# A change to a kernel

A Trainium2 kernel in Tile. Each change is traced through the code before it is run; then its result is given, and at the end why.

## The inputs

From the reference program:

~~~python
kernel_name = 'mk_adj_resnorm_d4_adj_512_1c36ef'
~~~

The reference program's inputs, by name, type and shape:

~~~text
x: float32 [128, 128, 512]
adj: float32 [128, 128]
L0_gnn_b: float32 [128]
L1_gnn_W: float32 [512, 512]
L1_gnn_a: float32 [1024, 1]
L1_gnn_beta: float32 [1]
L2_gnn_weight: float32 [512, 512]
L2_gnn_bias: float32 [512]
L3_gnn_Wq: float32 [512, 512]
L3_gnn_bq: float32 [512]
L3_gnn_Wk: float32 [512, 512]
L3_gnn_bk: float32 [512]
L3_gnn_Wv: float32 [512, 512]
L3_gnn_bv: float32 [512]
~~~

## The kernel

This version passes the check below. Lines that stand in the diff are not repeated here, as marked.

~~~python
# ... lines 1 to 3 stand in the diff
from concourse import mybir
from concourse.masks import make_identity
from concourse._compat import with_exitstack
F32 = mybir.dt.float32
AF = mybir.ActivationFunctionType
ALU = mybir.AluOpType
AX = mybir.AxisListType
P = 128
EPS = 1e-5
# ... lines 13 to 18 stand in the diff
    tc: tile.TileContext,
    x: bass.AP,
    adj: bass.AP,
    b0: bass.AP,
    w1: bass.AP,
    a1: bass.AP,
    beta: bass.AP,
    w2: bass.AP,
    bias2: bass.AP,
    wq: bass.AP,
    bq: bass.AP,
    wk: bass.AP,
    bk: bass.AP,
    wv: bass.AP,
    bv: bass.AP,
# ... lines 34 to 79 stand in the diff
        return t
    def load_row(v, name):
        t = const.tile([P, C], F32, tag=name, name=name)
        nc.gpsimd.dma_start(out=t, in_=v.partition_broadcast(P))
        return t
    def load_col(v, n, name):
# ... lines 86 to 105 stand in the diff
    nc.vector.memset(nhalf, -0.5)
    va_bufs = []
    for i in range(NV):
        t = const.tile([P, H, HD + 1], F32, tag=f"va{i}", name=f"va{i}")
# ... lines 110 to 311 stand in the diff
                ps[:, h % 2, f, :],
                qT4[g][r : r + HD, f, j * P : (j + 1) * P],
                kT4[g][r : r + HD, f, j * P : (j + 1) * P],
# ... lines 315 to 370 stand in the diff
]
_OUTS = [((128, 128, 512), "float32")]
def kernel(**inputs):
    import numpy as _np
    import concourse.bacc as _bacc
    import concourse.tile as _tile
    from concourse import mybir as _mybir
    from concourse.bass_utils import run_bass_kernel_spmd as _run
    nc = _bacc.Bacc("TRN2", target_bir_lowering=False, num_devices=1)
    arrays, args = {}, []
    for name in _INS:
        a = _np.ascontiguousarray(inputs[name])
        arrays[f"in_{name}_dram"] = a
        args.append(nc.dram_tensor(f"in_{name}_dram", a.shape, _mybir.dt.from_np(a.dtype), kind="ExternalInput").ap())
    for i, (shape, dtype) in enumerate(_OUTS):
        dt = _mybir.dt.from_np(_np.dtype(dtype))
        args.append(nc.dram_tensor(f"out_{i}_dram", shape, dt, kind="ExternalOutput").ap())
    with _tile.TileContext(nc) as tc:
        kernel_body(tc, *args)
    r = _run(nc, [arrays], core_ids=[0])
    got = tuple(r.results[0][f"out_{i}_dram"] for i in range(len(_OUTS)))
    return got[0]
~~~

## The check

Each version is built for the chip and then run in the instruction-level simulator with its race detector on. The run must end, and the outputs must be finite and agree with the reference within bounds. A version can fail by a data race, a semaphore race, a deadlock, NaN or inf, wrong values, a read of memory that it has not written, or a refusal by the build. The simulator fills memory that was never written with NaN and refuses most reads of bytes that still belong to an earlier tile. Tile gives a tile its slot at its first write; tiles of one tag take their slots in the order in which the code first writes them, while other ready work may be reordered; a deadlock over slots is found when the kernel is built.

## Change 1, to the kernel above

~~~diff
--- before.py
+++ after.py
@@ -1,3 +1,4 @@
+import heapq
 from contextlib import ExitStack
 import concourse.bass as bass
 import concourse.tile as tile
@@ -13,6 +14,96 @@
 ALPHA = 0.2
 NEG = -1000000000.0
 GB = 4
+HOP = 0.15
+class Plan:
+    def __init__(self, bufs):
+        self.heap, self.count = [], 0
+        self.engine = {}
+        self.left = dict(bufs)
+        self.parked = {tag: [] for tag in bufs}
+        self.marks, self.waiting = {}, {}
+        self.end = 0.0
+    def at(self, time, item):
+        heapq.heappush(self.heap, (time, self.count, item))
+        self.count += 1
+    def mark(self, key):
+        self.marks[key] = self.end
+        for gen, ready in self.waiting.pop(key, ()):
+            self.at(max(ready, self.end), gen)
+    def give(self, tag):
+        self.at(self.end, tag)
+    def resume(self, gen, ready):
+        while True:
+            try:
+                want = next(gen)
+            except StopIteration:
+                return
+            if want[0] == "mark":
+                if want[1] in self.marks:
+                    ready = max(ready, self.marks[want[1]])
+                    continue
+                self.waiting.setdefault(want[1], []).append((gen, ready))
+                return
+            if isinstance(want, str):
+                if self.left[want]:
+                    self.left[want] -= 1
+                    continue
+                self.parked[want].append((gen, ready))
+                return
+            self.at(ready, (gen, want))
+            return
+    def events(self, until):
+        while self.heap and self.heap[0][0] <= until:
+            time, _, item = heapq.heappop(self.heap)
+            if isinstance(item, str):
+                self.left[item] += 1
+                if self.parked[item]:
+                    self.left[item] -= 1
+                    gen, ready = self.parked[item].pop(0)
+                    self.end = max(ready, time)
+                    self.resume(gen, self.end)
+                continue
+            if not isinstance(item, tuple):
+                self.end = time
+                self.resume(item, time)
+                continue
+            gen, (engine, us, landing) = item
+            start = max(time, self.engine.get(engine, 0.0))
+            self.engine[engine] = start + us
+            self.end = start + us + landing + HOP
+            self.resume(gen, self.end)
+    def run(self, steps, total):
+        nxt = {name: 0 for name in steps}
+        now = 0.0
+        while any(nxt[name] < total[name] for name in steps):
+            self.events(now)
+            best, later = None, []
+            for name, (place, cost, waits, bufs, fn) in steps.items():
+                b = nxt[name]
+                if b >= total[name]:
+                    continue
+                marks = [self.marks.get(key) for key in waits(b)]
+                if any(m is None for m in marks) or any(self.left[t] < n for t, n in bufs(b).items()):
+                    continue
+                if marks and max(marks) > now:
+                    later.append(max(marks))
+                elif best is None or place(b) < best[0]:
+                    best = (place(b), name, b)
+            if best is None:
+                if self.heap:
+                    later.append(self.heap[0][0])
+                now = min(later)
+                continue
+            _, name, b = best
+            place, cost, waits, bufs, fn = steps[name]
+            nxt[name] += 1
+            for tag, n in bufs(b).items():
+                self.left[tag] -= n
+            now += cost
+            self.end = now + HOP
+            gen = fn(b)
+            self.resume(gen, self.end)
+        self.events(float("inf"))
 @with_exitstack
 def kernel_body(
     ctx: ExitStack,
@@ -34,46 +125,56 @@
     out: bass.AP,
 ):
     nc = tc.nc
+    ctx.enter_context(tc.manual_schedule())
     B, N, C = x.shape
     NCC = C // P
     H, HD = 8, 64
     QS = HD ** -0.5
-    NV = 6
-    const = ctx.enter_context(tc.tile_pool(name="const", bufs=1))
-    p_mm = ctx.enter_context(tc.tile_pool(name="p_mm", bufs=4, space=bass.MemoryType.PSUM))
-    p_tr = ctx.enter_context(tc.tile_pool(name="p_tr", bufs=2, space=bass.MemoryType.PSUM))
-    p_sc = ctx.enter_context(tc.tile_pool(name="p_sc", bufs=1, space=bass.MemoryType.PSUM))
-    xin = ctx.enter_context(tc.tile_pool(name="xin", bufs=3))
-    xs = ctx.enter_context(tc.tile_pool(name="xs", bufs=2))
-    xl = ctx.enter_context(tc.tile_pool(name="xl", bufs=10))
-    hbm = ctx.enter_context(tc.tile_pool(name="hbm", bufs=3, space=bass.MemoryType.DRAM))
-    turned = ctx.enter_context(tc.tile_pool(name="turned", bufs=2))
     Q = 32
     NQ = P // Q
-    def mm_tile(name):
-        return p_mm.tile([P, 512], F32, tag="mm", name=name)
-    def turn(src, dst, n, name):
-        d = hbm.tile([NQ, Q, NQ, n * Q], F32, tag=f"turn{n}", name=f"turn_hbm_{name}")
-        for a in range(NQ):
-            nc.sync.dma_start(
-                out=d[:, :, a, :].rearrange("b c x -> c b x"),
-                in_=src[a * Q : (a + 1) * Q].rearrange("p b n r -> p b (n r)"),
-            )
-        def land():
-            t = turned.tile([P, NQ, n, Q], F32, tag=f"turn{n}", name=f"turn_{name}")
-            nc.sync.dma_start(out=t.rearrange("p a n r -> p (a n r)"), in_=d.rearrange("b c a x -> (b c) (a x)"))
-            nc.vector.transpose(dst.rearrange("p n (a c) -> p a n c", a=NQ), t)
-        return land
-    def tr_tile(name):
-        return p_tr.tile([P, 512], F32, tag="tr", name=name)
+    EARLY, LATE = GB, 2
+    sb_bufs = {
+        "x0": 3, "x1": 3, "x2": 2, "x2b": 2, "x3": 2, "x3b": 10, "xp": 3, "junk": 1,
+        "s2_bc": 2, "e": 2, "pe": 2, "att": 1, "attT": 2, "zT": 1, "yT": 1, "elu_r": 1,
+        "xT4": 2, "qT4": 2, "kT4": 2, "sm": 1, "pr": 1, "pT": 2, "o": 1,
+        "turn1": 2, "turn4": 2, "turn8": 2,
+    }
+    ps_bufs = {"mm": 4, "tr": 2, "sc": 1}
+    hbm_bufs = {"s2_hbm": 3, "turn_hbm1": 3, "turn_hbm4": 3, "turn_hbm8": 3}
+    NV = 4
+    const = ctx.enter_context(tc.tile_pool(name="const", bufs=1))
+    psum = ctx.enter_context(tc.tile_pool(name="psum", bufs=1, space=bass.MemoryType.PSUM))
+    hbm = ctx.enter_context(tc.tile_pool(name="hbm", bufs=1, space=bass.MemoryType.DRAM))
+    sb = ctx.enter_context(tc.tile_pool(name="sb", bufs=1))
+    small = ctx.enter_context(tc.tile_pool(name="small", bufs=8))
+    plan = Plan({**sb_bufs, **ps_bufs, **hbm_bufs, "va": NV})
+    def ps_tile(tag, name):
+        shape = [P, 2, H // 2, P] if tag == "sc" else [P, 512]
+        return psum.tile(shape, F32, tag=tag, name=name, bufs=ps_bufs[tag])
+    def sb_tile(tag, shape, name):
+        return sb.tile(shape, F32, tag=tag, name=name, bufs=sb_bufs[tag])
+    def get(tag, shape, name):
+        yield tag
+        return sb_tile(tag, shape, name)
+    def get_hbm(tag, shape, name):
+        yield tag
+        return hbm.tile(shape, F32, tag=tag, name=name, bufs=hbm_bufs[tag])
+    def dve(us):
+        return ("DVE", us, 0.0)
+    def act(us):
+        return ("ACT", us, 0.0)
+    def pool(us):
+        return ("POOL", us, 0.0)
+    def sp(us, landing):
+        return ("SP", us, landing)
+    adj_sb = const.tile([P, P], F32, tag="adj", name="adj_sb")
+    nc.sync.dma_start(out=adj_sb, in_=adj)
     x0 = {}
     def load_x(b):
-        x0[b] = xin.tile([P, C], F32, tag="x0", name=f"x0_{b}")
+        x0[b] = yield from get("x0", [P, C], f"x0_{b}")
+        yield sp(0.35, 2.5 if b > 2 else 7.0)
         nc.sync.dma_start(out=x0[b], in_=x[b])
-    adj_sb = const.tile([P, P], F32, tag="adj", name="adj_sb")
-    nc.sync.dma_start(out=adj_sb, in_=adj)
-    for b in range(3):
-        load_x(b)
+        plan.mark(("x0", b))
     def load_w(w, name):
         t = const.tile([P, NCC, C], F32, tag=name, name=name)
         nc.scalar.dma_start(out=t, in_=w.rearrange("(c p) f -> p c f", p=P))
@@ -86,20 +187,27 @@
         t = const.tile([P, n], F32, tag=name, name=name)
         nc.gpsimd.dma_start(out=t, in_=v.rearrange("(c p) -> p c", p=P))
         return t
+    a_flat = a1.rearrange("f o -> (f o)")
+    a_bc = []
+    for i in range(2):
+        t = sb_tile("xp", [P, C], f"a_bc{i}")
+        nc.gpsimd.dma_start(out=t, in_=a_flat[i * C : (i + 1) * C].partition_broadcast(P))
+        a_bc.append(t)
+        plan.left["xp"] -= 1
+    b0_col = load_col(b0, 1, "b0_col")
     w1_sb = load_w(w1, "w1_sb")
+    ident = const.tile([P, P], F32, tag="ident", name="ident")
+    make_identity(nc, ident)
+    beta_col = const.tile([P, 1], F32, tag="beta", name="beta_col")
+    nc.gpsimd.dma_start(out=beta_col, in_=beta.partition_broadcast(P))
     w2_sb = load_w(w2, "w2_sb")
     wv_sb = load_w(wv, "wv_sb")
     wq_sb = load_w(wq, "wq_sb")
     wk_sb = load_w(wk, "wk_sb")
     bias2_bc = load_row(bias2, "bias2_bc")
     bv_bc = load_row(bv, "bv_bc")
-    b0_col = load_col(b0, 1, "b0_col")
     bq_col = load_col(bq, NCC, "bq_col")
     bk_col = load_col(bk, NCC, "bk_col")
-    beta_col = const.tile([P, 1], F32, tag="beta", name="beta_col")
-    nc.gpsimd.dma_start(out=beta_col, in_=beta.partition_broadcast(P))
-    ident = const.tile([P, P], F32, tag="ident", name="ident")
-    make_identity(nc, ident)
     ones = const.tile([P, P], F32, tag="ones", name="ones")
     nc.vector.memset(ones, 1.0)
     nhalf = const.tile([P, 1], F32, tag="nhalf", name="nhalf")
@@ -110,202 +218,320 @@
         nc.vector.memset(t, 1.0)
         va_bufs.append(t)
     adjT = const.tile([P, P], F32, tag="adjT", name="adjT")
-    ps = tr_tile("ps_adjT")
+    ps = ps_tile("tr", "ps_adjT")
     nc.tensor.transpose(ps[:, :P], adj_sb, ident)
     nc.vector.tensor_copy(adjT, ps[:, :P])
     mask = const.tile([P, P], F32, tag="mask", name="mask")
     nc.vector.tensor_scalar(mask, adj_sb, 0.0, NEG, ALU.is_equal, ALU.mult)
     mask_bc = mask.unsqueeze(1).to_broadcast([P, H, P])
     beta_id = const.tile([P, P], F32, tag="beta_id", name="beta_id")
-    nc.vector.tensor_scalar(beta_id, ident, beta_col, None, ALU.mult)
     bq_s = const.tile([P, NCC], F32, tag="bq_s", name="bq_s")
-    nc.vector.tensor_scalar(bq_s, bq_col, QS, None, ALU.mult)
     wa_bc = [const.tile([P, C], F32, tag=f"wa_bc{i}", name=f"wa_bc{i}") for i in range(2)]
-    with tc.tile_pool(name="setup", bufs=2) as setup:
-        a_flat = a1.rearrange("f o -> (f o)")
-        for i in range(2):
-            a_bc = setup.tile([P, C], F32, tag="a_bc", name=f"a_bc{i}")
-            nc.gpsimd.dma_start(out=a_bc, in_=a_flat[i * C : (i + 1) * C].partition_broadcast(P))
-            ps = mm_tile(f"ps_wa{i}")
+    plan.engine["DVE"] = 7.0
+    def w1_a():
+        yield sp(0.0, 9.0)
+        for i in (1, 0):
+            yield "mm"
+            ps = ps_tile("mm", f"ps_wa{i}")
             for c in range(NCC):
-                junk = setup.tile([P, C], F32, tag="junk", name=f"wa_junk{i}_{c}")
-                col = setup.tile([P, 1], F32, tag="col", name=f"wa_col{i}_{c}")
+                junk = yield from get("junk", [P, C], f"wa_junk{i}_{c}")
+                dg = yield from get("att", [P, P], f"wa_diag{i}_{c}")
+                yield dve(1.1)
+                col = small.tile([P, 1], F32, tag="col", name=f"wa_col{i}_{c}")
                 nc.vector.scalar_tensor_tensor(
-                    junk, w1_sb[:, c, :], 1.0, a_bc, ALU.mult, ALU.mult, accum_out=col
+                    junk, w1_sb[:, c, :], 1.0, a_bc[i], ALU.mult, ALU.mult, accum_out=col
                 )
-                dg = setup.tile([P, P], F32, tag="diag", name=f"wa_diag{i}_{c}")
                 nc.vector.tensor_scalar(dg, ident, col, None, ALU.mult)
                 nc.tensor.matmul(ps[:, c * P : (c + 1) * P], ones, dg, start=True, stop=True)
+                plan.give("junk")
+                plan.give("att")
+            plan.give("xp")
+            yield ("PE", 0.5, 0.0)
+            yield dve(0.7)
             nc.vector.tensor_copy(wa_bc[i], ps)
-    work = ctx.enter_context(tc.tile_pool(name="work", bufs=2))
-    grp = ctx.enter_context(tc.tile_pool(name="grp", bufs=2))
-    small = ctx.enter_context(tc.tile_pool(name="small", bufs=4))
+            plan.give("mm")
+            plan.mark(("wa", i))
+        yield dve(0.5)
+        nc.vector.tensor_scalar(bq_s, bq_col, QS, None, ALU.mult)
+        nc.vector.tensor_scalar(beta_id, ident, beta_col, None, ALU.mult)
+        plan.mark("beta_id")
     st = [dict() for _ in range(B)]
     def layernorm(src, dst, name, on_act=True):
+        yield dve(0.86)
         stats = small.tile([P, 6], F32, tag="stats", name=f"stats_{name}")
         nc.vector.bn_stats(stats, src)
         mv = small.tile([P, 2], F32, tag="mv", name=f"mv_{name}")
         nc.vector.bn_aggr(mv, stats)
+        yield pool(0.8 if not on_act else 1.1)
         ve = small.tile([P, 1], F32, tag="ve", name=f"ve_{name}")
         nc.gpsimd.tensor_scalar(ve, mv[:, 1:2], EPS, None, ALU.add)
         rstd = small.tile([P, 1], F32, tag="rstd", name=f"rstd_{name}")
         nc.gpsimd.tensor_tensor(rstd, ve, nhalf, ALU.pow)
         if not on_act:
+            yield dve(0.55)
             nc.vector.tensor_scalar(dst, src, mv[:, 0:1], rstd, ALU.subtract, ALU.mult)
             return
         nmr = small.tile([P, 1], F32, tag="nmr", name=f"nmr_{name}")
         nc.gpsimd.tensor_scalar(nmr, mv[:, 0:1], rstd, -1.0, ALU.mult, ALU.mult)
+        yield act(0.82)
         nc.scalar.activation(dst, src, AF.Identity, bias=nmr, scale=rstd)
+        plan.give("xp")
+    def turn(src, tag, dst, n, name):
+        d = yield from get_hbm(f"turn_hbm{n}", [NQ, Q, NQ, n * Q], f"turn_hbm_{name}")
+        yield sp(1.4, {1: 4.5, 4: 3.5, 8: 3.0}[n])
+        for a in range(NQ):
+            nc.sync.dma_start(
+                out=d[:, :, a, :].rearrange("b c x -> c b x"),
+                in_=src[a * Q : (a + 1) * Q].rearrange("p b n r -> p b (n r)"),
+            )
+        plan.give(tag)
+        t = yield from get(f"turn{n}", [P, NQ, n, Q], f"turn_{name}")
+        yield sp(0.4, {1: 2.5, 4: 3.0, 8: 5.5}[n])
+        nc.sync.dma_start(out=t.rearrange("p a n r -> p (a n r)"), in_=d.rearrange("b c a x -> (b c) (a x)"))
+        plan.give(f"turn_hbm{n}")
+        yield dve({1: 0.3, 4: 0.7, 8: 1.25}[n])
+        nc.vector.transpose(dst.rearrange("p n (a c) -> p a n c", a=NQ), t)
+        plan.give(f"turn{n}")
     def l0(b):
         s = st[b]
+        x1 = sb_tile("x1", [P, C], f"x1_{b}")
         xin_b = x0.pop(b)
-        ps = mm_tile(f"psA_{b}")
+        ps = ps_tile("mm", f"psA_{b}")
         nc.tensor.matmul(ps, adjT, xin_b, start=True, stop=True)
+        yield dve(0.9)
         mx = small.tile([P, 1], F32, tag="mx0", name=f"mx0_{b}")
         nc.vector.tensor_reduce(mx, ps, AX.X, ALU.max)
         rl = small.tile([P, 1], F32, tag="rl", name=f"rl_{b}")
         nc.vector.tensor_scalar(rl, mx, b0_col, 0.0, ALU.add, ALU.max)
-        xp = work.tile([P, C], F32, tag="xp", name=f"xp0_{b}", bufs=3)
+        plan.give("mm")
+        xp = yield from get("xp", [P, C], f"xp0_{b}")
+        yield act(0.72)
         nc.scalar.activation(xp, xin_b, AF.Identity, bias=rl)
-        x1 = xs.tile([P, C], F32, tag="x1", name=f"x1_{b}", bufs=3)
-        layernorm(xp, x1, f"0_{b}")
+        plan.give("x0")
+        if b + 3 < B:
+            plan.at(plan.end, load_x(b + 3))
+        yield from layernorm(xp, x1, f"0_{b}")
         s["x1"] = x1
         cols = []
-        for i in range(2):
-            junk = work.tile([P, C], F32, tag="junk", name=f"junk{i}_{b}", bufs=1)
+        for i in (1, 0):
+            yield ("mark", ("wa", i))
+            junk = yield from get("junk", [P, C], f"junk{i}_{b}")
+            yield dve(0.78)
             col = small.tile([P, 1], F32, tag=f"s{i}", name=f"s{i}_{b}")
             nc.vector.scalar_tensor_tensor(
                 junk, x1, 1.0, wa_bc[i], ALU.mult, ALU.mult, accum_out=col
             )
+            plan.give("junk")
             cols.append(col)
-        s["s1"] = cols[0]
-        d = hbm.tile([P, 1], F32, tag="s2", name=f"s2_hbm_{b}")
-        nc.sync.dma_start(out=d, in_=cols[1])
-        s["s2_hbm"] = d
-    def l0_land(b):
-        s = st[b]
-        s2 = work.tile([P, P], F32, tag="s2_bc", name=f"s2_bc_{b}")
-        nc.sync.dma_start(out=s2, in_=s.pop("s2_hbm").rearrange("p o -> (p o)").partition_broadcast(P))
-        s["s2"] = s2
-    def l1_att(b):
-        s = st[b]
-        e = work.tile([P, P], F32, tag="e", name=f"e_{b}")
-        t = work.tile([P, P], F32, tag="e_t", name=f"e_t_{b}", bufs=1)
-        nc.vector.tensor_scalar(t, s.pop("s2"), s.pop("s1"), None, ALU.add)
-        nc.vector.scalar_tensor_tensor(e, t, ALPHA, t, ALU.mult, ALU.max)
+            if i and b < EARLY:
+                dg = yield from get("s2_bc", [P, P], f"diag_{b}")
+                yield dve(0.3)
+                nc.vector.tensor_scalar(dg, ident, col, None, ALU.mult)
+                s["diag"] = dg
+                plan.mark(("diag", b))
+        s2, s["s1"] = cols
+        if b < EARLY:
+            plan.mark(("s1", b))
+            return
+        d = yield from get_hbm("s2_hbm", [P, 1], f"s2_hbm_{b}")
+        yield sp(0.35, 7.5)
+        nc.sync.dma_start(out=d, in_=s2)
+        s2_bc = yield from get("s2_bc", [P, P], f"s2_bc_{b}")
+        yield sp(0.35, 4.0)
+        nc.sync.dma_start(out=s2_bc, in_=d.rearrange("p o -> (p o)").partition_broadcast(P))
+        plan.give("s2_hbm")
+        yield from attention(b, s2_bc, "s2_bc")
+    def l1_s2(b):
+        ps = ps_tile("tr", f"ps_s2_{b}")
+        nc.tensor.matmul(ps[:, :P], ones, st[b].pop("diag"), start=True, stop=True)
+        plan.give("s2_bc")
+        yield from attention(b, ps[:, :P], "tr")
+    def attention(b, s2_bc, tag):
+        s = st[b]
+        e = yield from get("e", [P, P], f"e_{b}")
+        yield dve(1.25)
+        nc.vector.tensor_scalar(e, s2_bc, s.pop("s1"), None, ALU.add)
+        plan.give(tag)
+        nc.vector.scalar_tensor_tensor(e, e, ALPHA, e, ALU.mult, ALU.max)
         nc.vector.tensor_tensor(e, e, adj_sb, ALU.mult)
         nm = small.tile([P, 1], F32, tag="nm1", name=f"nm1_{b}")
         nc.vector.tensor_reduce(nm, e, AX.X, ALU.max, negate=True)
-        pe = work.tile([P, P], F32, tag="pe", name=f"pe_{b}")
+        pe = yield from get("pe", [P, P], f"pe_{b}")
+        yield act(0.6)
         den = small.tile([P, 1], F32, tag="den1", name=f"den1_{b}")
         nc.scalar.activation(pe, e, AF.Exp, bias=nm, accum_out=den)
+        plan.give("e")
+        yield ("mark", "beta_id")
+        att = yield from get("att", [P, P], f"att_{b}")
+        yield dve(0.5)
         rd = small.tile([P, 1], F32, tag="rd1", name=f"rd1_{b}")
         nc.vector.reciprocal(rd, den)
-        att = work.tile([P, P], F32, tag="att", name=f"att_{b}", bufs=1)
         nc.vector.scalar_tensor_tensor(att, pe, rd, beta_id, ALU.mult, ALU.add)
-        attT = work.tile([P, 1, P], F32, tag="attT", name=f"attT_{b}")
-        s["attT_land"] = turn(att.rearrange("p (b n c) -> p b n c", b=NQ, n=1), attT, 1, f"att_{b}")
-        s["attT"] = attT
+        plan.give("pe")
+        if b < EARLY:
+            s["att"] = att
+            plan.mark(("att", b))
+            return
+        s["attT"] = yield from get("attT", [P, 1, P], f"attT_{b}")
+        yield from turn(att.rearrange("p (b n c) -> p b n c", b=NQ, n=1), "att", s["attT"], 1, f"att_{b}")
+        plan.mark(("attT", b))
     def l1_attT(b):
-        st[b].pop("attT_land")()
+        ps = ps_tile("tr", f"ps_attT_{b}")
+        nc.tensor.transpose(ps[:, :P], st[b].pop("att"), ident)
+        plan.give("att")
+        attT = yield from get("attT", [P, 1, P], f"attT_{b}")
+        yield act(0.25)
+        nc.scalar.copy(attT[:, 0, :], ps[:, :P])
+        plan.give("tr")
+        st[b]["attT"] = attT
+        plan.mark(("attT", b))
     def l1_zT(b):
         s = st[b]
         attT = s.pop("attT")[:, 0, :]
-        ps = tr_tile(f"ps_zT_{b}")
+        ps = ps_tile("tr", f"ps_zT_{b}")
         for c in range(NCC):
             nc.tensor.matmul(
                 ps[:, c * P : (c + 1) * P], s["x1"][:, c * P : (c + 1) * P], attT, start=True, stop=True
             )
-        zT = work.tile([P, C], F32, tag="zT", name=f"zT_{b}", bufs=1)
+        plan.give("attT")
+        zT = yield from get("zT", [P, C], f"zT_{b}")
+        yield act(0.6)
         nc.scalar.copy(zT, ps)
+        plan.give("tr")
         s["zT"] = zT
+        plan.mark(("zT", b))
+    def product(name, lhsT, rhs):
+        ps = ps_tile("mm", f"ps_{name}")
+        for c in range(NCC):
+            nc.tensor.matmul(ps, lhsT(c), rhs(c), start=(c == 0), stop=(c == NCC - 1))
+        return ps
     def l1_out(b):
         s = st[b]
         zT = s.pop("zT")
-        ps = mm_tile(f"ps_z_{b}")
-        for c in range(NCC):
-            nc.tensor.matmul(
-                ps, zT[:, c * P : (c + 1) * P], w1_sb[:, c, :], start=(c == 0), stop=(c == NCC - 1)
-            )
-        r = work.tile([P, C], F32, tag="elu_r", name=f"elu_r_{b}", bufs=1)
+        ps = product(f"z_{b}", lambda c: zT[:, c * P : (c + 1) * P], lambda c: w1_sb[:, c, :])
+        plan.give("zT")
+        r = yield from get("elu_r", [P, C], f"elu_r_{b}")
+        yield act(1.22)
         nc.scalar.activation(r, ps, AF.Relu, scale=-1.0)
         nc.scalar.activation(r, r, AF.Exp, scale=-1.0)
-        xp = work.tile([P, C], F32, tag="xp", name=f"xp1_{b}", bufs=3)
+        xp = yield from get("xp", [P, C], f"xp1_{b}")
+        yield dve(1.4)
         nc.vector.scalar_tensor_tensor(xp, ps, 0.0, s.pop("x1"), ALU.max, ALU.add)
+        plan.give("mm")
         nc.vector.scalar_tensor_tensor(xp, r, -1.0, xp, ALU.add, ALU.add)
-        x2 = xs.tile([P, C], F32, tag="x2", name=f"x2_{b}")
-        layernorm(xp, x2, f"1_{b}")
-        xb = xs.tile([P, C], F32, tag="x2b", name=f"x2b_{b}")
+        plan.give("x1")
+        plan.give("elu_r")
+        x2 = yield from get("x2", [P, C], f"x2_{b}")
+        yield from layernorm(xp, x2, f"1_{b}")
+        s["x2"] = x2
+        plan.mark(("x2", b))
+        xb = yield from get("x2b", [P, C], f"x2b_{b}")
+        yield pool(1.28)
         nc.gpsimd.tensor_tensor(xb, x2, bias2_bc, ALU.add)
-        s["x2"], s["x2b"] = x2, xb
+        s["x2b"] = xb
+        done_x2(b)
+    def done_x2(b):
+        st[b]["x2_uses"] = st[b].get("x2_uses", 0) + 1
+        if st[b]["x2_uses"] == 2:
+            plan.give("x2")
     def l2_yT(b):
         s = st[b]
         x2 = s.pop("x2")
-        ps = tr_tile(f"ps_yT_{b}")
+        ps = ps_tile("tr", f"ps_yT_{b}")
         for c in range(NCC):
             nc.tensor.matmul(
                 ps[:, c * P : (c + 1) * P], x2[:, c * P : (c + 1) * P], adjT, start=True, stop=True
             )
-        yT = work.tile([P, C], F32, tag="yT", name=f"yT_{b}", bufs=1)
+        done_x2(b)
+        yT = yield from get("yT", [P, C], f"yT_{b}")
+        yield act(0.6)
         nc.scalar.copy(yT, ps)
+        plan.give("tr")
         s["yT"] = yT
+        plan.mark(("yT", b))
+    xT4, qT4, kT4 = {}, {}, {}
+    uses = {}
     def l2_out(b):
         s = st[b]
         yT = s.pop("yT")
-        ps = mm_tile(f"ps_y_{b}")
-        for c in range(NCC):
-            nc.tensor.matmul(
-                ps, yT[:, c * P : (c + 1) * P], w2_sb[:, c, :], start=(c == 0), stop=(c == NCC - 1)
-            )
-        xp = work.tile([P, C], F32, tag="xp", name=f"xp2_{b}", bufs=3)
+        ps = product(f"y_{b}", lambda c: yT[:, c * P : (c + 1) * P], lambda c: w2_sb[:, c, :])
+        plan.give("yT")
+        xp = yield from get("xp", [P, C], f"xp2_{b}")
+        yield dve(0.7)
         nc.vector.tensor_tensor(xp, ps, s.pop("x2b"), ALU.add)
-        x3 = xs.tile([P, NQ, NCC, Q], F32, tag="x3", name=f"x3_{b}")
+        plan.give("mm")
+        plan.give("x2b")
         by_block = "p (n b c) -> p b n c"
-        layernorm(xp.rearrange(by_block, b=NQ, c=Q), x3, f"2_{b}")
-        xb = xl.tile([P, C], F32, tag="x3b", name=f"x3b_{b}")
-        nc.gpsimd.tensor_tensor(
-            xb.rearrange(by_block, b=NQ, c=Q), x3, bv_bc.rearrange(by_block, b=NQ, c=Q), ALU.add
-        )
-        s["x3"], s["x3b"] = x3, xb
-    xT4, qT4, kT4 = {}, {}, {}
-    def l3_xT(b):
-        s = st[b]
+        x3 = yield from get("x3", [P, C], f"x3_{b}")
+        early = b < EARLY
+        x3_n = x3 if early else x3.rearrange("p (b n c) -> p n b c", b=NQ, c=Q)
+        x3_v = x3 if early else x3.rearrange("p (b n c) -> p b n c", b=NQ, c=Q)
+        def view(t):
+            return t if early else t.rearrange(by_block, b=NQ, c=Q)
+        yield from layernorm(view(xp), x3_v, f"2_{b}")
         g, j = divmod(b, GB)
         if j == 0:
-            xT4[g] = grp.tile([P, NCC, GB, P], F32, tag="xT4", name=f"xT4_{g}")
-        s["xT_land"] = turn(s.pop("x3"), xT4[g][:, :, j, :], NCC, f"x3_{b}")
-    def l3_xT_land(b):
-        st[b].pop("xT_land")()
+            xT4[g] = yield from get("xT4", [P, NCC, GB, P], f"xT4_{g}")
+            uses[g] = 0
+        if early:
+            s["x3"] = x3
+            plan.mark(("x3", b))
+        xb = yield from get("x3b", [P, C], f"x3b_{b}")
+        yield pool(1.28)
+        nc.gpsimd.tensor_tensor(view(xb), x3_v, view(bv_bc), ALU.add)
+        s["x3b"] = xb
+        if early:
+            plan.mark(("x3b", b))
+            return
+        yield from turn(x3_v, "x3", xT4[g][:, :, j, :], NCC, f"x3_{b}")
+        plan.mark(("xT", b))
+    def l3_xT(b):
+        g, j = divmod(b, GB)
+        x3 = st[b].pop("x3")
+        ps = ps_tile("tr", f"ps_xT_{b}")
+        for c in range(NCC):
+            nc.tensor.transpose(ps[:, c * P : (c + 1) * P], x3[:, c * P : (c + 1) * P], ident)
+        plan.give("x3")
+        yield act(0.6)
+        nc.scalar.copy(xT4[g][:, :, j, :], ps.rearrange("p (c n) -> p c n", c=NCC))
+        plan.give("tr")
+        plan.mark(("xT", b))
+    def done_xT(g):
+        uses[g] += 1
+        if uses[g] == 3 * GB:
+            plan.give("xT4")
     def l3_v(b):
         g, j = divmod(b, GB)
-        ps = mm_tile(f"ps_v_{b}")
-        for c in range(NCC):
-            nc.tensor.matmul(
-                ps, xT4[g][:, c, j, :], wv_sb[:, c, :], start=(c == 0), stop=(c == NCC - 1)
+        ps = product(f"v_{b}", lambda c: xT4[g][:, c, j, :], lambda c: wv_sb[:, c, :])
+        done_xT(g)
+        yield act(0.58)
+        nc.scalar.copy(va_bufs[b % NV][:, :, 0:HD], ps.rearrange("p (h d) -> p h d", h=H))
+        plan.give("mm")
+        plan.mark(("va", b))
+    def l3_qk(n):
+        outs, w = (qT4, wq_sb) if n == "q" else (kT4, wk_sb)
+        def step(t):
+            g, f = divmod(t, GB)
+            if f == 0:
+                outs[g] = sb_tile(f"{n}T4", [P, NCC, GB * P], f"{n}T4_{g}")
+            ps = product(
+                f"{n}_{g}_{f}",
+                lambda c: w[:, c, f * P : (f + 1) * P],
+                lambda c: xT4[g][:, c, :, :].rearrange("p b n -> p (b n)"),
             )
-        nc.scalar.copy(va_bufs[b % NV][:, :, 0:HD], ps.rearrange("p (h d) -> p h d", h=H))
-    def l3_qk(g, f):
-        if f == 0:
-            qT4[g] = grp.tile([P, NCC, GB * P], F32, tag="qT4", name=f"qT4_{g}")
-            kT4[g] = grp.tile([P, NCC, GB * P], F32, tag="kT4", name=f"kT4_{g}")
-        for w, n in ((wq_sb, "q"), (wk_sb, "k")):
-            ps = mm_tile(f"ps_{n}_{g}_{f}")
-            for c in range(NCC):
-                nc.tensor.matmul(
-                    ps,
-                    w[:, c, f * P : (f + 1) * P],
-                    xT4[g][:, c, :, :].rearrange("p b n -> p (b n)"),
-                    start=(c == 0),
-                    stop=(c == NCC - 1),
-                )
+            done_xT(g)
+            yield act(0.7)
             if n == "q":
                 nc.scalar.activation(qT4[g][:, f, :], ps, AF.Identity, bias=bq_s[:, f : f + 1], scale=QS)
             else:
                 nc.scalar.activation(kT4[g][:, f, :], ps, AF.Identity, bias=bk_col[:, f : f + 1])
+            plan.give("mm")
+            plan.mark((n, g, f))
+        return step
     def l3_scores(b):
         s = st[b]
         g, j = divmod(b, GB)
-        ps = p_sc.tile([P, 2, H // 2, P], F32, tag="sc", name=f"ps_sc_{b}")
+        ps = ps_tile("sc", f"ps_sc_{b}")
         for h in range(H):
             f, r = h // 2, (h % 2) * HD
             nc.tensor.matmul(
@@ -315,56 +541,128 @@
                 start=True,
                 stop=True,
             )
-        sm = work.tile([P, H, P], F32, tag="sm", name=f"sm_{b}", bufs=1)
+        if j == GB - 1:
+            plan.give("qT4")
+            plan.give("kT4")
+        sm = yield from get("sm", [P, H, P], f"sm_{b}")
+        yield dve(1.22)
         nc.vector.tensor_tensor(sm, ps.rearrange("p e f n -> p (e f) n"), mask_bc, ALU.add)
+        plan.give("sc")
+        yield dve(1.2)
         nm = small.tile([P, H], F32, tag="nm3", name=f"nm3_{b}")
         nc.vector.tensor_reduce(nm, sm, AX.X, ALU.max, negate=True)
-        pr = work.tile([P, NQ, H, Q], F32, tag="pr", name=f"pr_{b}", bufs=1)
+        late = b >= B - LATE
+        pr = yield from get("pr", [P, H * P], f"pr_{b}")
+        pr_q = pr.rearrange("p (b h c) -> p b h c", b=NQ, h=H)
         for i in range(H):
-            nc.scalar.activation(
-                pr[:, :, i, :], sm[:, i, :].rearrange("p (b c) -> p b c", b=NQ), AF.Exp, bias=nm[:, i : i + 1]
+            yield act(0.31)
+            dst, src = pr[:, i * P : (i + 1) * P], sm[:, i, :]
+            if not late:
+                dst, src = pr_q[:, :, i, :], src.rearrange("p (b c) -> p b c", b=NQ)
+            nc.scalar.activation(dst, src, AF.Exp, bias=nm[:, i : i + 1])
+        plan.give("sm")
+        if late:
+            s["pr"] = pr
+            plan.mark(("pr", b))
+            return
+        s["pT"] = yield from get("pT", [P, H, P], f"pT_{b}")
+        yield from turn(pr_q, "pr", s["pT"], H, f"pr_{b}")
+        plan.mark(("pT", b))
+    def l3_pT(i):
+        b = B - LATE + i
+        pr = st[b].pop("pr")
+        s = st[b]
+        pss = [ps_tile("tr", f"ps_pT_{b}_{e}") for e in range(2)]
+        for e in range(2):
+            for f in range(4):
+                c = (4 * e + f) * P
+                nc.tensor.transpose(pss[e][:, f * P : (f + 1) * P], pr[:, c : c + P], ident)
+        plan.give("pr")
+        s["pT"] = yield from get("pT", [P, H, P], f"pT_{b}")
+        for e in range(2):
+            yield act(0.6) if e == 0 else dve(0.7)
+            dst = s["pT"][:, 4 * e : 4 * e + 4, :].rearrange("p f n -> p (f n)")
+            if e == 0:
+                nc.scalar.copy(dst, pss[e])
+            else:
+                nc.vector.tensor_copy(dst, pss[e])
+            plan.give("tr")
+        plan.mark(("pT", b))
+    def l3_av(i):
+        b, hh = divmod(i, 2)
+        s = st[b]
+        pT = s["pT"]
+        va = va_bufs[b % NV]
+        ps = ps_tile("mm", f"ps_av_{b}_{hh}")
+        av = ps[:, : 4 * (HD + 1)].rearrange("p (h d) -> p h d", h=4)
+        for i in range(4):
+            h = hh * 4 + i
+            nc.tensor.matmul(
+                av[:, i, :], pT[:, (h % 2) * 4 + h // 2, :], va[:, h, :], start=True, stop=True
             )
-        pT = work.tile([P, H, P], F32, tag="pT", name=f"pT_{b}", bufs=2)
-        s["pT_land"] = turn(pr, pT, H, f"pr_{b}")
-        s["pT"] = pT
-    def l3_pT(b):
-        st[b].pop("pT_land")()
-    def l3_out(b):
-        s = st[b]
-        pT = s.pop("pT")
-        va = va_bufs[b % NV]
-        o = work.tile([P, H, HD], F32, tag="o", name=f"o_{b}", bufs=1)
-        for hh in range(2):
-            ps = mm_tile(f"ps_av_{b}_{hh}")
-            av = ps[:, : 4 * (HD + 1)].rearrange("p (h d) -> p h d", h=4)
-            for i in range(4):
-                h = hh * 4 + i
-                nc.tensor.matmul(
-                    av[:, i, :], pT[:, (h % 2) * 4 + h // 2, :], va[:, h, :], start=True, stop=True
-                )
-            rd = small.tile([P, 4, 1], F32, tag="rd3", name=f"rd3_{b}_{hh}")
-            nc.vector.reciprocal(rd, av[:, :, HD : HD + 1])
-            nc.vector.tensor_tensor(
-                o[:, hh * 4 : hh * 4 + 4, :], av[:, :, 0:HD], rd.to_broadcast([P, 4, HD]), ALU.mult
-            )
-        xp = work.tile([P, C], F32, tag="xp", name=f"xp3_{b}", bufs=3)
+        if hh == 0:
+            s["o"] = sb_tile("o", [P, H, HD], f"o_{b}")
+        else:
+            plan.give("va")
+            plan.give("pT")
+        o = s["o"]
+        yield dve(0.6)
+        rd = small.tile([P, 4, 1], F32, tag="rd3", name=f"rd3_{b}_{hh}")
+        nc.vector.reciprocal(rd, av[:, :, HD : HD + 1])
+        nc.vector.tensor_tensor(
+            o[:, hh * 4 : hh * 4 + 4, :], av[:, :, 0:HD], rd.to_broadcast([P, 4, HD]), ALU.mult
+        )
+        plan.give("mm")
+        if hh == 0:
+            return
+        xp = yield from get("xp", [P, C], f"xp3_{b}")
+        yield pool(1.28)
         nc.gpsimd.tensor_tensor(xp, o.rearrange("p h d -> p (h d)"), s.pop("x3b"), ALU.add)
-        layernorm(xp, xp, f"3_{b}", on_act=False)
+        plan.give("x3b")
+        plan.give("o")
+        yield from layernorm(xp, xp, f"3_{b}", on_act=False)
+        yield sp(0.35, 2.0)
         nc.sync.dma_start(out=out[b], in_=xp)
-    steps = (
-        (l0_land, 1), (l1_attT, 2), (l3_xT_land, 4), (l3_pT, 12),
-        (l3_out, 12), (l3_scores, 11), (l2_yT, 3), (l1_zT, 2), (l0, 0), (l1_att, 1),
-        (l3_v, 7), (l1_out, 2), (l2_out, 3), (l3_xT, 3),
-    )
-    for t in range(B + 13):
-        if t + 3 < B:
-            load_x(t + 3)
-        for fn, off in steps:
-            if 0 <= t - off < B:
-                fn(t - off)
-        g, f = divmod(t - 7, GB)
-        if 0 <= g < B // GB:
-            l3_qk(g, f)
+        plan.give("xp")
+    row = ["av0", "av1", "sc", "v", "yT", "q", "y", "l0", "zT", "k", "z"]
+    turns = {"av0": 12, "av1": 12, "sc": 11, "v": 9, "yT": 3, "q": 7, "y": 3, "l0": 0, "zT": 2, "k": 7, "z": 2}
+    R = len(row)
+    def place(name):
+        return lambda b: (b + turns[name]) * R + row.index(name)
+    def need(*tags):
+        return lambda b: {t: tags.count(t) for t in tags}
+    def per_group(tag):
+        return lambda t: {"mm": 1, tag: 1} if t % GB == 0 else {"mm": 1}
+    def group(b):
+        return [("xT", GB * (b // GB) + j) for j in range(GB)]
+    early = lambda name, after: (lambda b: place(name)(b) - 0.5 + after)
+    av_place = lambda i: (i // 2 + turns["av0"]) * R + i % 2
+    steps = {
+        "l0": (place("l0"), 0.87, lambda b: [("x0", b)], need("mm", "x1"), l0),
+        "s2": (early("l0", 0.1), 0.25, lambda b: [("diag", b), ("s1", b)], need("tr"), l1_s2),
+        "attT": (early("zT", 0.0), 0.12, lambda b: [("att", b)], need("tr"), l1_attT),
+        "zT": (place("zT"), 0.9, lambda b: [("attT", b)], need("tr"), l1_zT),
+        "z": (place("z"), 3.45, lambda b: [("zT", b)], need("mm"), l1_out),
+        "yT": (place("yT"), 0.93, lambda b: [("x2", b)], need("tr"), l2_yT),
+        "y": (place("y"), 3.45, lambda b: [("yT", b)], need("mm"), l2_out),
+        "xT": (early("y", 1.0), 0.55, lambda b: [("x3", b), ("x3b", b)], need("tr"), l3_xT),
+        "v": (place("v"), 3.45, lambda b: [("xT", b)], need("mm", "va"), l3_v),
+        "q": (place("q"), 3.45, group, per_group("qT4"), l3_qk("q")),
+        "k": (place("k"), 3.45, group, per_group("kT4"), l3_qk("k")),
+        "sc": (
+            place("sc"), 1.1,
+            lambda b: [(n, b // GB, f) for n in "qk" for f in range(NCC)],
+            need("sc"), l3_scores,
+        ),
+        "pT": (lambda i: place("sc")(B - LATE + i) + 0.5, 0.9, lambda i: [("pr", B - LATE + i)], need("tr", "tr"), l3_pT),
+        "av": (av_place, 0.93, lambda i: [("pT", i // 2), ("va", i // 2)], lambda i: {"mm": 1, "o": 1 - i % 2}, l3_av),
+    }
+    total = {name: B for name in steps}
+    total.update(s2=EARLY, attT=EARLY, xT=EARLY, pT=LATE, av=2 * B)
+    for b in range(3):
+        plan.at(1.0, load_x(b))
+    plan.at(0.0, w1_a())
+    plan.run(steps, total)
 _INS = [
     "x", "adj", "L0_gnn_b", "L1_gnn_W", "L1_gnn_a", "L1_gnn_beta", "L2_gnn_weight", "L2_gnn_bias",
     "L3_gnn_Wq", "L3_gnn_bq", "L3_gnn_Wk", "L3_gnn_bk", "L3_gnn_Wv", "L3_gnn_bv",
~~~

### Trace

1. Hunks in order.
 - A `Plan` class simulates engines on the host and decides emission order. It counts tag slots in `left`.
 - `manual_schedule()` is entered. Pools merge into `const`, `psum`, `hbm`, `sb` and `small`; `NV` goes 6 to 4 and `small` goes 4 to 8.
 - The two `a_bc` rows move into tag `xp`, and loads are reordered.
 - Setup of `wa_bc`, `bq_s` and `beta_id` becomes generator `w1_a`, using tags `mm`, `junk` and `att`.
 - `layernorm`, `turn` and the `l*` functions become generators with `give` and `mark`.
 - Batches 0 to 3 use PE paths: `diag` with `ones`, `l1_attT`, `l3_xT`. The last two use `l3_pT`.
 - `l3_qk` splits into q and k, `l3_out` into two `l3_av` halves, and a step table replaces the loop.

2. SBUF bytes per partition.
 - `const`: five weights 40960, two rows 4096, six [P,P] tiles 3072, `wa_bc` 4096, `va` 4×2080=8320, six small columns padded to 32 B 192. Sum 60736.
 - `sb`: 26 row slots (x0 3, x1 3, x2 2, x2b 2, x3 2, x3b 10, xp 3, junk 1) 53248. s2_bc, e, pe, att, attT take 9×512=4608. zT, yT, elu_r 6144. xT4, qT4, kT4 49152. sm, pr, pT 16384, o 2048, turn tags 1024+4096+8192=13312. Sum 144896.
 - `small`: 15 tags×8×32=3840.
 - Total 209472, against about 208 KiB=212992 usable by the Trainium skill's SBUF page. It fits by about 3,400 B.

3. PSUM: `mm` 4 banks, `tr` 2, and `sc` is 2·4·128·4=4096 B, so 2 banks. Eight banks exactly. Each `ps` product writes at most 512 fp32.

4. Could a tile be first written while every slot of its tag still has a later access in emission order?
 - `left` falls at the step start or in `get`, and rises only through `give`, so each `give` must follow the last emitted access.
 - x1: read by the two `junk` operations, by zT's matmuls, and last by `s.pop("x1")` in `l1_out`; `give("x1")` follows.
 - x2: two users, and `done_x2` gives at the second.
 - xT4: 4 v, 4 q and 4 k products make 12, matching `3 * GB`.
 - qT4 and kT4: given after the matmuls of j=3.
 - va and pT: given at hh=1 after its matmuls, and hh=0's came earlier.
 - x3 early: given in `l3_xT`, whose waits include `("x3b", b)`, so the GpSimd read is already emitted. Late: given after the four DMAs of `turn`.
 Every count closes.

5. `xp` starts with two `a_bc` tiles and `left["xp"]` at 1. `w1_a` handles i=1 first and gives `xp` after its four products. Does freeing the second tile before the first hurt? Slots come from a free pool rather than by rotation, so the freed slot is usable. `mm` is taken by `yield "mm"` and given after the copy.

6. Can `w1_a` and the batches block each other in the plan? `l0` asks for `junk` only after `("mark", ("wa", i))`. `attention` asks for `att` only after `beta_id` is marked, which comes after `w1_a` has given back `att`. There is no cycle. The key `want[0] == "mark"` cannot match a tag string, whose element 0 is one letter.

7. Writer before reader, by name.
 - `wa_bc[1]` and `wa_bc[0]` are read behind their marks, and `beta_id` behind its own.
 - `bq_s` is written just before that mark, and q needs xT of four batches, which need attention, so it comes later.
 - `s["s1"]` is set before `mark(("s1", b))`; step `s2` waits for that and the diag.
 - `s["x2b"]` is filled by GpSimd after x2 is marked. `l2_out` pops it after its products, which need yT first. z(b) is at turn b+2 and y(b) at b+3, with about 6.4 us of av, sc and v plus 4.4 us of yT and q between. The add costs 1.28.

8. Could `xT4[g]` be used before it exists? For j=0 of group g≥2 the slot of g-2 is needed.
 - Its last user is v(4g-5) at turn 4g+4, row 3. y(4g) runs at turn 4g+3, row 6, so its generator parks.
 - y(4g+1) is at turn 4g+4, row 6, after v. v(4g-5) needs va from av(4g-9), planned at turn 4g+3, and so is free on the nominal order.
 - A turn costs about 5×3.45+5.7=23 us, while scores to pT takes about 20 us after sc, which leaves one turn. The lookup holds on this order, though with thin support.
 - Group 0 and 1 slots are free at once.

9. Slot counts in the middle. x3b is written at b+3 and freed at b+12, so about nine of ten live. For `va`, v(b) at b+9 needs av(b-4) at b+8. kT4 for group g starts at 4g+7, and the last scores of g-2 are at 4g+6. `small` has 8 slots; s0 and s1 columns live no longer than x1 (3), and layernorm columns are bounded by xp (3).

10. Values of the early paths. `ones`ᵀ times diag(s2) puts s2[n] in every row, equal to the broadcast DMA. `l1_attT` transposes att whole. `l3_xT` writes `"p (c n) -> p c n"`, matching `xT4[:, c, j, :]`; early x3 and x3b are in plain order, late x3 is block ordered with `view`, and x3b is plain in both.

11. Values of the last two batches. `pr[:, i*P:(i+1)*P]` holds block i=e·4+f. `l3_pT` transposes block 4e+f into `pT[:, 4e+f]`, and av reads `(h % 2) * 4 + h // 2`. They agree. It takes two `tr` slots by `need("tr","tr")`, each given after its copy. `pT` may park there, but av of earlier batches frees it.

12. Engine legality. `attention` on VectorE reads one PSUM input with a pointer scalar. GpSimd operands (x3, o, xb, mv) are all SBUF. PSUM outputs come only from PE. The in-place `e` operations name identical addresses, with two sources, so no 2-port mode applies.

13. PSUM flags. Single matmuls into disjoint columns use start and stop together. A chain of four has its bank alone. A later start clears bits but not finished data, so results stand. Tile still orders each cross-engine access to a bank, and manual order does not remove semaphores.

14. Tail. Totals are B, EARLY, LATE and 2·B; q and k trips t=0..127 give g up to 31. After the loop `events(inf)` drains the last generators, including the output DMA of av(127).

15. Forecast: no fault follows from the printed lines. The riskiest new access is `xT4[g]` by batch 4g+1 while batch 4g waits for a slot, closed by the place of v ahead of y in `row`. The plan's own timing leaves a small residual risk of a stall or missing key at build.

Verdict before the run: it passes the check (chance of passing: 80 in 100).

### Result

The version passed the check. It also gave the right result on a Trainium2 chip.

## Why change 1 passed

A near version read memory that it had not written, or went out of bounds:

~~~text
RuntimeError: Attempt to read data for sbuf tensor wa_bc1_125 (id: 32) accessed memory that's uninitialized
~~~

From that version to this one:

~~~diff
--- before.py
+++ after.py
@@ -22,5 +22,5 @@
         self.left = dict(bufs)
         self.parked = {tag: [] for tag in bufs}
-        self.marks = {}
+        self.marks, self.waiting = {}, {}
         self.end = 0.0
     def at(self, time, item):
@@ -29,4 +29,6 @@
     def mark(self, key):
         self.marks[key] = self.end
+        for gen, ready in self.waiting.pop(key, ()):
+            self.at(max(ready, self.end), gen)
     def give(self, tag):
         self.at(self.end, tag)
@@ -36,4 +38,10 @@
                 want = next(gen)
             except StopIteration:
+                return
+            if want[0] == "mark":
+                if want[1] in self.marks:
+                    ready = max(ready, self.marks[want[1]])
+                    continue
+                self.waiting.setdefault(want[1], []).append((gen, ready))
                 return
             if isinstance(want, str):
@@ -55,4 +63,8 @@
                     self.end = max(ready, time)
                     self.resume(gen, self.end)
+                continue
+            if not isinstance(item, tuple):
+                self.end = time
+                self.resume(item, time)
                 continue
             gen, (engine, us, landing) = item
@@ -240,6 +252,8 @@
             plan.give("mm")
             plan.mark(("wa", i))
+        yield dve(0.5)
+        nc.vector.tensor_scalar(bq_s, bq_col, QS, None, ALU.mult)
         nc.vector.tensor_scalar(beta_id, ident, beta_col, None, ALU.mult)
-        nc.vector.tensor_scalar(bq_s, bq_col, QS, None, ALU.mult)
+        plan.mark("beta_id")
     st = [dict() for _ in range(B)]
     def layernorm(src, dst, name, on_act=True):
@@ -296,9 +310,10 @@
         plan.give("x0")
         if b + 3 < B:
-            plan.at(plan.end, (load_x(b + 3), ("SP", 0.0, 0.0)))
+            plan.at(plan.end, load_x(b + 3))
         yield from layernorm(xp, x1, f"0_{b}")
         s["x1"] = x1
         cols = []
         for i in (1, 0):
+            yield ("mark", ("wa", i))
             junk = yield from get("junk", [P, C], f"junk{i}_{b}")
             yield dve(0.78)
@@ -347,4 +362,5 @@
         nc.scalar.activation(pe, e, AF.Exp, bias=nm, accum_out=den)
         plan.give("e")
+        yield ("mark", "beta_id")
         att = yield from get("att", [P, P], f"att_{b}")
         yield dve(0.5)
@@ -645,6 +661,6 @@
     total.update(s2=EARLY, attT=EARLY, xT=EARLY, pT=LATE, av=2 * B)
     for b in range(3):
-        plan.at(1.0, (load_x(b), ("SP", 0.0, 0.0)))
-    plan.at(0.0, (w1_a(), ("SP", 0.0, 0.0)))
+        plan.at(1.0, load_x(b))
+    plan.at(0.0, w1_a())
     plan.run(steps, total)
 _INS = [
~~~

The easiest place to break is the setup overlap. `w1_a` is now a planned generator, so `wa_bc[i]` is written by `nc.vector.tensor_copy(wa_bc[i], ps)` only when the host model reaches it. The `scalar_tensor_tensor` in `l0` reads `wa_bc[i]` from another generator.

By the model's own costs, `w1_a` and the first batch's chain reach those lines at nearly the same time. `xp` and `junk` counts do not order them.

`yield ("mark", ("wa", i))` before the `junk` request does. `resume` parks the generator in `waiting` until `plan.mark(("wa", i))`, which follows the copy, and `mark` then puts it back on the heap. So the copy is emitted first. The deciding rule comes from the code and the message: with `manual_schedule()`, a read emitted before its only write has no writer to depend on.

The near version lacked that yield and the waiting list. Its message names `wa_bc1_125` as uninitialized. The printed code reads `wa_bc[1]` in one place only, the `scalar_tensor_tensor` into `junk` with i=1, which each batch runs first, since that loop runs `(1, 0)`.

The same edit gates `beta_id` with `yield ("mark", "beta_id")` ahead of the `att` write. `bq_s` is written before that mark too. No run shows a failure of those two.

The trace in hindsight. The forecast was right. Step 7 decided it: "`wa_bc[1]` and `wa_bc[0]` are read behind their marks, and `beta_id` behind its own". Step 6 also rests on these marks. Recounted: 60736 + 144896 + 3840 = 209472 bytes, eight PSUM banks, and a turn of 17.25 + 5.66 = 22.91 us.

Step 15 chose `xT4[g]` as the riskiest access, while the near version broke at `wa_bc1`. Steps 7 and 8 closed `x2b` and `xT4` by planned timing and place, not by a mark. The built program settles those doubts for these costs and this batch count only. Step 5 rested on free-pool slot choice, which the pass supports. The trace named no second fault.

To carry over. When a change moves setup writes into generators emitted by a hand-made schedule under manual ordering, find for each setup tile the gate that makes its write be emitted before the first read. Slot counts and modelled times alone do not give that order.
